# A change to a kernel

A Trainium2 kernel in raw Bass. Each change is traced through the code before it is run; then its result is given, and at the end why.

## The inputs

From the reference program:

~~~python
kernel_name = 'mk_sandwich_d1_jaxref_r8_7b3f67'
_drawn_inputs = setup_inputs
def setup_inputs(seed: int=0):
    np.random.seed(seed)
    _w = jnp.asarray
    def _L0_attn_setup():
        import jax, jax.numpy as jnp
        import numpy as np
        B, S, D, H, HD = (2, 256, 128, 16, 64)
        key = jax.random.key(seed)
        ks = jax.random.split(key, 5)
        sc = 1.0 / np.sqrt(D)
        return {'x': jax.random.normal(ks[0], (B, S, D), jnp.float32), 'Wq': jax.random.normal(ks[1], (D, H, HD), jnp.float32) * sc, 'bq': jnp.zeros((H, HD), jnp.float32), 'Wk': jax.random.normal(ks[2], (D, H, HD), jnp.float32) * sc, 'bk': jnp.zeros((H, HD), jnp.float32), 'Wv': jax.random.normal(ks[3], (D, H, HD), jnp.float32) * sc, 'bv': jnp.zeros((H, HD), jnp.float32), 'Wo': jax.random.normal(ks[4], (H, HD, D), jnp.float32) * (1.0 / np.sqrt(H * HD)), 'bo': jnp.zeros((D,), jnp.float32)}
    _L0_attn_in = _L0_attn_setup()
    def _L0_ffn_setup():
        import jax, jax.numpy as jnp
        import numpy as np
        D_MODEL, D_FF, RANK = (128, 512, 32)
        B, S = (4, 512)
        key = jax.random.key(seed)
        ks = jax.random.split(key, 7)
        return {'x': jax.random.normal(ks[0], (B, S, D_MODEL), dtype=jnp.float32), 'U1': jax.random.normal(ks[1], (D_MODEL, RANK), dtype=jnp.float32) * 0.02, 'V1': jax.random.normal(ks[2], (RANK, D_FF), dtype=jnp.float32) * 0.02, 'b1': jnp.zeros((D_FF,), dtype=jnp.float32), 'U2': jax.random.normal(ks[3], (D_FF, RANK), dtype=jnp.float32) * 0.02, 'V2': jax.random.normal(ks[4], (RANK, D_MODEL), dtype=jnp.float32) * 0.02, 'b2': jnp.zeros((D_MODEL,), dtype=jnp.float32)}
    _L0_ffn_in = _L0_ffn_setup()
    _d = {'L0_attn_x': _L0_attn_in['x'], 'L0_attn_Wq': _L0_attn_in['Wq'], 'L0_attn_bq': _L0_attn_in['bq'], 'L0_attn_Wk': _L0_attn_in['Wk'], 'L0_attn_bk': _L0_attn_in['bk'], 'L0_attn_Wv': _L0_attn_in['Wv'], 'L0_attn_bv': _L0_attn_in['bv'], 'L0_attn_Wo': _L0_attn_in['Wo'], 'L0_attn_bo': _L0_attn_in['bo'], 'L0_ffn_U1': _L0_ffn_in['U1'], 'L0_ffn_V1': _L0_ffn_in['V1'], 'L0_ffn_b1': _L0_ffn_in['b1'], 'L0_ffn_U2': _L0_ffn_in['U2'], 'L0_ffn_V2': _L0_ffn_in['V2'], 'L0_ffn_b2': _L0_ffn_in['b2']}
    _x0 = _d['L0_attn_x']
    _d['L0_attn_x'] = jax.random.normal(jax.random.fold_in(jax.random.key(seed), 1), (2, 2048, 128), dtype=_x0.dtype)
    del _x0
    return _d
def setup_inputs(seed=0):
    import zlib
    import numpy as np
    out = dict(_drawn_inputs(seed))
    spreads = {'L0_attn_bq': (0.0, 0.269),
     'L0_attn_bk': (0.0, 0.8),
     'L0_attn_bv': (0.0, 0.1),
     'L0_attn_bo': (0.0, 0.1),
     'L0_ffn_b1': (0.0, 0.408),
     'L0_ffn_b2': (0.0, 0.1)}
    factors = {'L0_ffn_U1': 8.0, 'L0_ffn_V1': 8.0, 'L0_ffn_U2': 3.36, 'L0_ffn_V2': 2.795}
    for name, (base, spread) in spreads.items():
        noise = np.random.default_rng([zlib.crc32(name.encode()), seed]).standard_normal(out[name].shape)
        drawn = base * np.exp(spread * noise) if base else spread * noise
        out[name] = jnp.asarray(drawn.astype(out[name].dtype))
    for name, factor in factors.items():
        out[name] = (out[name] * factor).astype(out[name].dtype)
    return out
~~~

## The kernel

This version passes the check below. Parts that the changes do not touch are left out, as marked.

~~~python
import concourse.bass as bass
from concourse import mybir
from contextlib import ExitStack
F32 = mybir.dt.float32
F32R = mybir.dt.float32r
ALU = mybir.AluOpType
ACT = mybir.ActivationFunctionType
AX = mybir.AxisListType
P = 128
B, S, D = 2, 2048, 128
H, HD = 16, 64
FF, RANK = 512, 32
EPS = 1e-5
PAIRS = H // 2
T = S // P
CH = 512
NC = S // CH
TC = CH // P
SCALE = float(HD) ** -0.5
UNITS = PAIRS * B
CHUNKS = UNITS * NC
STEPS = CHUNKS * T
DOUBLES = STEPS // 2
PER_CHUNK = T // 2
RING = 8
Q_RING = 4
SHARE, GROUP = 192, 4
LAST_SHARE = 384
LEAD = 22
# ... lines 30 to 47 stand in the diff
R1 = [469, 477, 485, 493, 501, 503, 508]
T1 = [470, 478, 486, 494, 502, 503, 508]
X1 = [471, 479, 487, 495, 503, 504, 509]
ST2 = [472, 480, 488, 496, 503, 505, 510]
R2 = [473, 481, 489, 497, 505, 506, 511]
# ... lines 53 to 59 left out
SPLIT = 3 * RANK
def keys_at(u, c, d):
    at = K_AT if u else FIRST_K_AT
    return (u + 1, at[c, d]) if (c, d) in at and u + 1 < UNITS else None
def keys_in(n):
    return keys_at(n // (PER_CHUNK * NC), n // PER_CHUNK % NC, n % PER_CHUNK) if n >= 0 else None
def values_at(u, c, d):
    if u == 0 and (c, d) in OWN_V_AT:
        return 0, *OWN_V_AT[c, d]
    at = V_AT if u else FIRST_V_AT
    return (u + 1, *at[c, d]) if (c, d) in at and u + 1 < UNITS else None
# ... lines 71 to 74 left out
def ffn_at(n, stage):
    return [g for g, at in enumerate(stage) if at == n]
def spare_banks():
    out = {}
    def use(*key):
        out[key] = f"r{len(out) % 3}"
    for n in range(DOUBLES):
        G, u, c, d = n // PER_CHUNK, n // (PER_CHUNK * NC), n // PER_CHUNK % NC, n % PER_CHUNK
        for st in (2 * n + LEAD, 2 * n + LEAD + 1):
            for h in range(2 if st < STEPS else 0):
                use("max", 2 * st + h)
        if keys_at(u, c, d):
            v, k = keys_at(u, c, d)
            use("K", v * NC + k)
        if values_at(u, c, d):
            v, t0, nt = values_at(u, c, d)
            use("V", v * T + t0)
        if d == Q_AT and G + 2 < CHUNKS:
# ... lines 93 to 98 stand in the diff
        if n == CENTRE_AT:
            use("U")
        for g in ffn_at(n, XT):
            use("xT", g)
        for g in ffn_at(n, P_AT):
            use("p", g)
        if d == L_AT and 0 < G <= CHUNKS - COLUMN_CHUNKS:
            use("L", G - 1)
        if n in COLUMNS_AT:
            use("L", COLUMNS_AT[n])
# ... lines 109 to 111 left out
    for k, key in enumerate(order):
        out[key] = ("r0", "r1", "r2", "o")[k % 4]
    return out
SPARE = spare_banks()
def build(nc, x, Wq, bq, Wk, bk, Wv, bv, Wo, bo, U1, V1, b1, U2, V2, b2, out):
    x_v = x.rearrange("b (t p) d -> p (b t) d", p=P)
    out_v = out.rearrange("b (t p) d -> p (b t) d", p=P)
    wq_v = Wq.rearrange("d (i h) k -> i d (h k)", h=2)
    wk_v = Wk.rearrange("d (i h) k -> i d (h k)", h=2)
    wv_v = Wv.rearrange("d (i h) k -> i d (h k)", h=2)
# ... lines 122 to 128 stand in the diff
            return ctx.enter_context(nc.sbuf_tensor(name, shape, dt))
        ident = sb("ident", [P, P])
        ones = sb("ones", [P, HD])
        m_all = sb("m_all", [P, 2, CH])
        xnT = sb("xnT", [P, B * S])
# ... lines 134 to 140 stand in the diff
        key_diff = sb("key_diff", [P, CH])
        kd_hi = sb("kd_hi", [P, 2, S], F32R)
        kd_lo = sb("kd_lo", [P, 2, S], F32R)
        q_hi = sb("q_hi", [P, Q_RING, CH], F32R)
        q_lo = sb("q_lo", [P, Q_RING, CH], F32R)
        v_sb = sb("v_sb", [P, 2, T, P])
        probs = sb("probs", [P, RING, 2, CH])
        total = sb("total", [P, 2, 2, CH])
        denom = sb("denom", [P, 2, CH])
# ... lines 150 to 163 left out
        bo_sb = sb("bo_sb", [P, D])
# ... lines 165 to 173 left out
        v2 = sb("v2", [P, D])
        b2r = sb("b2r", [P, D])
        xn = sb("xn", [P, 2, TC, D])
# ... lines 177 to 185 left out
        bank = {"s00": score_ps[0][:, 0, :], "s01": score_ps[0][:, 1, :], "s10": score_ps[1][:, 0, :],
                "s11": score_ps[1][:, 1, :], "r0": spare_ps[:, 0, :], "r1": spare_ps[:, 1, :], "r2": spare_ps[:, 2, :],
                "o": o_ps[:]}
        names = """half_ready ident_ready const_ready x_in0 x_in1 x_in2 x_in3 x_in4 x_in5 x_in6 x_in7 bo_in
            eps_added minus_mean stats_done mv_done rstd_done xn_done
# ... lines 191 to 202 stand in the diff
        f = {n: ctx.enter_context(nc.semaphore(n)) for n in f_names}
        g_in = [f["g_in0"], f["g_in1"]]
        out_dma = [f[f"out_dma{j}"] for j in range(4)]
        FFN_W_N = 16 * (3 + 3 + 1 + 1 + FF // P + 1)
# ... lines 207 to 209 left out
        hT = [v_sb[:, 0].rearrange("p t n -> p (t n)").rearrange("p (f n) -> p f n", f=FF // P),
# ... lines 211 to 223 left out
        def earlier_keys(c):
            if c == 0:
                return [(BACK, CH, key_flat[:, 0:BACK])]
            if c % 2:
                return [(0, CH, key_flat[:, BACK:BACK + CH])]
# ... lines 229 to 234 stand in the diff
        FIRST_V_BANK = "s10"
        FIRST_LATE_X = {13: 4, 15: 5, 17: 6, 18: 7}
        FIRST_MAX_BANKS = [("r0", "r1"), ("s00", "s01")] * (T // 2 + 1) + [("s10", "s11"), ("r0", "r1"), ("o", "r2"), ("r0", "r1")]
        def max_bank(n, h):
            return FIRST_MAX_BANKS[n][h] if n < LEAD else SPARE["max", 2 * n + h]
# ... lines 240 to 242 left out
        class Pe:
# ... lines 244 to 246 left out
            def take(self, name, kind, n):
                pe = self.pe
                was, k = self.user.get(name, (None, 0))
                if was == "xnT":
                    pe.wait_ge(s["xnT_done"], k + 1)
                elif was == "K" and k < NC:
                    pe.wait_ge(s["key_done"], k + 1)
                elif was == "Q" and k < 2:
                    pe.wait_ge(s["first_copied"], k + 1)
                elif was == "K":
                    pe.wait_ge(s["diff_done"], k + 1)
                elif was == "Q":
                    pe.wait_ge(s["q_split"], k - 1)
                elif was == "V":
                    pe.wait_ge(s["v_done"], k)
                elif was == "L":
                    pe.wait_ge(s["denom_copied"], k + 1)
                elif was == "Wo":
                    pe.wait_ge(s["y_done"], k + 1)
                elif was == "max":
                    pe.wait_ge(s["max_done"], k + 1)
                elif was == "o":
# ... lines 269 to 274 stand in the diff
                    pe.wait_ge(f["f_h"], k + 1)
                elif was is not None:
                    pe.wait_ge(f[{"xT": "f_xT", "p": "f_low", "q": "f_q", "z": "f_z"}[was]], k + 1)
                self.user[name] = (kind, n)
                return bank[name]
            def project_k(self, u, c, name=None):
                pe, b, slot = self.pe, u % B, u // B % 2
                ps = self.take(name or SPARE["K", u * NC + c], "K", u * NC + c)
                if c == 0:
                    pe.wait_ge(w_in[slot], W_DMA_N * (u // B // 2 + 1))
                if u < B:
                    pe.wait_ge(s["xnT_done"], u * NC + c + 1)
                cols = slice(b * S + c * CH, b * S + (c + 1) * CH)
                for h in range(2):
                    last = nc.tensor.matmul(ps[half(h), :], w_qkv[:, slot, 1, half(h)], xnT[:, cols], start=True, stop=True)
                last.then_inc(s["k_ps"], 1)
            def project_q(self, G, name=None):
                u, c = G // NC, G % NC
                b, slot = u % B, u // B % 2
                ps = self.take(name or SPARE["Q", G], "Q", G)
                cols = slice(b * S + c * CH, b * S + (c + 1) * CH)
                for h in range(2):
                    last = nc.tensor.matmul(ps[half(h), :], w_qkv[:, slot, 0, half(h)], xnT[:, cols], start=True, stop=True)
                last.then_inc(s["q_ps"], 1)
            def project_v(self, u, t0, nt, name=None):
                b, slot, at = u % B, u // B % 2, u * T + t0
                ps = self.take(name or SPARE["V", at], "V", at + nt)
                for t in range(nt):
                    for k in range(2):
                        at0 = b * S + (t0 + t) * P + k * HD
                        last = nc.tensor.matmul(ps[half(k), t * P:(t + 1) * P], xnT[:, at0:at0 + HD],
                                                w_qkv[:, slot, 2, :], start=True, stop=True)
                last.then_inc(s["v_ps"], nt)
            def max_pair(self, n):
                pe = self.pe
                G, qt, kc = max_step(n)
                u, b = G // NC, G // NC % B
                ps = [self.take(max_bank(n, h), "max", 2 * n + h) for h in range(2)]
# ... lines 313 to 316 left out
                for h in range(2):
                    last = nc.tensor.matmul(ps[h], q_hi[half(h), G % Q_RING, qt * P:(qt + 1) * P],
                                            k_hi[half(h), b, kc * CH:(kc + 1) * CH], start=True, stop=True)
                last.then_inc(s["max_ready"], 1)
            def scores(self, st):
                pe = self.pe
                G, kt, u, b, j = st // T, st % T, st // (T * NC), st // (T * NC) % B, st % 2
                if kt == 0 and G >= 2:
                    pe.wait_ge(s["q_split"], G - 1)
                elif kt == 0:
# ... lines 327 to 334 left out
                for h in range(2):
                    nc.tensor.matmul(score_ps[j][:, h, :], kd_hi[half(h), b, keys], q_hi[half(h), G % Q_RING, :],
                                     start=False, stop=False, skip_group_check=True)
                for h in range(2):
                    nc.tensor.matmul(score_ps[j][:, h, :], kd_hi[half(h), b, keys], q_lo[half(h), G % Q_RING, :],
                                     start=False, stop=False, skip_group_check=True)
                for h in range(2):
                    last = nc.tensor.matmul(score_ps[j][:, h, :], kd_lo[half(h), b, keys], q_hi[half(h), G % Q_RING, :],
                                            start=False, stop=True, skip_group_check=True)
                last.then_inc(s["score_ready"], 1)
            def values(self, st):
                pe = self.pe
                G, kt, u, b = st // T, st % T, st // (T * NC), st // (T * NC) % B
                if kt == 0:
                    self.take("o", "o", G)
                if u == 0 and kt % TC == 0:
                    pe.wait_ge(s["v_done"], kt + TC)
                elif st % (T * NC) == 0:
                    pe.wait_ge(s["v_done"], (u + 1) * T)
                pe.wait_ge(s["exp_done"], st + 1)
                for h in range(2):
                    last = nc.tensor.matmul(o_ps[half(h), :], v_sb[:, b, kt, half(h)], probs[:, st % RING, h, :],
                                            start=(kt == 0), stop=(kt == T - 1))
                last.then_inc(s["pv_done"], 1)
            def denominators(self, G):
                self.pe.wait_ge(s["sum_done"], (G + 1) * ADDS)
                self.pe.wait_ge(s["merge_done"], G + 1)
                ps = self.take(SPARE["L", G], "L", G)
                for h in range(2):
                    for k in range(2):
                        at = (2 * h + k) * 32
                        last = nc.tensor.matmul(ps[at:at + 32, 0:CH // 2], ones[:, 0:32],
                                                total[:, G % 2, h, k * (CH // 2):(k + 1) * (CH // 2)], start=True, stop=True)
                last.then_inc(s["denom_ps_ready"], 1)
            def column_denominators(self, G):
# ... lines 370 to 373 left out
                ps = self.take(SPARE["L", G], "L", G)
                for h in range(2):
                    for t in range(TC):
                        last = nc.tensor.matmul(ps[:, h * TC + t:h * TC + t + 1], total[:, G % 2, h, t * P:(t + 1) * P], ones[:, 0:1],
                                                start=True, stop=True)
                last.then_inc(s["denom_ps_ready"], 1)
            def head_projections(self, G):
                self.pe.wait_ge(s["o_copied"], G + 1)
                ps = [self.take(SPARE[f"Wo{h}", G], "Wo", G) for h in range(2)]
                for t in range(TC):
                    for h in range(2):
                        last = nc.tensor.matmul(ps[h][:, t * D:(t + 1) * D], o_sb[half(h), G % 2, t * P:(t + 1) * P],
                                                w_o[half(h), G // (B * NC) % 2, :], start=True, stop=True)
                last.then_inc(s["wo_ps_ready"], 1)
            def out_projection(self, G):
                self.pe.wait_ge(s["o_norm_done"], G + 1)
                ps = self.take(SPARE["Wo", G], "Wo", G)
                for t in range(TC):
                    for k in range(2):
                        at0 = t * P + k * HD
                        last = nc.tensor.matmul(ps[half(k), t * D:(t + 1) * D], o_sb[:, G % 2, at0:at0 + HD],
                                                w_o[:, G // (B * NC) % 2, :], start=True, stop=True)
                last.then_inc(s["wo_ps_ready"], 1)
            def transpose_x(self, g):
                ps = self.take(FIRST_XT_BANK[g], "xnT", g)
                self.pe.wait_ge(s["xn_done"], TC * (g + 1))
# ... lines 400 to 405 stand in the diff
                for k in range(2):
                    last = nc.tensor.matmul(ps[half(k), 0:SPLIT], ones[:], u1[:], start=True, stop=True)
                last.then_inc(f["f_u1_ps"], 1)
                self.user[SPARE["U",]] = "U", 0
            def xn_columns(self, g):
                self.pe.wait_ge(f["f_xn"], g + 1)
                ps = self.take(SPARE["xT", g], "xT", g)
                for t in range(TC):
                    last = nc.tensor.transpose(ps[:, t * P:(t + 1) * P], xn[:, g % 2, t, :], ident[:])
                last.then_inc(f["f_xT_ps"], 1)
            def low_rank(self, g):
# ... lines 417 to 419 left out
                ps = self.take(SPARE["p", g], "p", g)
                nc.tensor.matmul(ps[0:SPLIT, :], u1[:], xnT2[:, g % 2, :], start=True, stop=True).then_inc(f["f_p_ps"], 1)
            def hidden(self, g):
# ... lines 423 to 425 left out
                for k in range(FF // P):
                    ps = self.take(H_BANKS[k], "h", g * (FF // P) + k)
                    nc.tensor.matmul(ps, v1_split[:, k * P:(k + 1) * P], pT[g], start=True, stop=True).then_inc(f["f_h_ps"], 1)
            def second_rank(self, g):
                ps = self.take(SPARE["q", g], "q", g)
                for k in range(FF // P):
                    self.pe.wait_ge(f["f_h"], g * (FF // P) + k + 1)
                    last = nc.tensor.matmul(ps[k * RANK:(k + 1) * RANK, :], u2[:, k, :], hT[g % 2][:, k, :], start=True, stop=True)
                last.then_inc(f["f_q_ps"], 1)
            def outputs(self, g):
# ... lines 436 to 438 left out
                ps = self.take(SPARE["z", g], "z", g)
                for t in range(TC):
                    last = nc.tensor.matmul(ps[:, t * D:(t + 1) * D], q_parts[:, g % 2, t * P:(t + 1) * P], v2[:], start=True, stop=True)
                last.then_inc(f["f_z_ps"], 1)
        def pe_program(pe):
# ... lines 444 to 461 left out
            for n in range(7, LEAD):
# ... lines 463 to 465 left out
                if n == 10:
                    me.project_v(0, 0, TC, FIRST_V_BANK)
                if n in FIRST_LATE_X:
                    me.transpose_x(FIRST_LATE_X[n])
            for n in range(DOUBLES):
# ... lines 471 to 479 left out
                if values_at(u, c, d):
                    me.project_v(*values_at(u, c, d))
                if d == Q_AT and G + 2 < CHUNKS:
                    me.project_q(G + 2)
                if projected_at(G, d) is not None:
# ... lines 485 to 490 stand in the diff
                    me.xn_columns(g)
                for g in ffn_at(n, P_AT):
                    me.low_rank(g)
                if n:
# ... lines 495 to 534 left out
        def act_k(act, u, c, name=None):
            n = u * NC + c
            ps = bank[name or SPARE["K", n]]
# ... lines 538 to 540 left out
            nc.scalar.activation(k_hi[:, u % B, c * CH:(c + 1) * CH], ps, ACT.Identity,
                                 bias=b_qk[:, u // B % 2, 1:2]).then_inc(s["k_hi_done"], 1)
            if n >= 1:
                act.wait_ge(s["diff_done"], n)
            if c == 0:
                if u:
                    act.wait_ge(s["k_split"], n)
                nc.scalar.activation(key_diff[:, 0:BACK], ps[:, 0:BACK], ACT.Identity, bias=b_qk[:, u // B % 2, 1:2])
            nc.scalar.activation(key_f32[:, c % 2, :], ps, ACT.Identity, bias=b_qk[:, u // B % 2, 1:2]).then_inc(s["key_done"], 1)
        def act_k_high(act, u, c):
            n = u * NC + c
            act.wait_ge(s["diff_done"], n + 1)
# ... lines 553 to 558 stand in the diff
            if G >= Q_RING:
                act.wait_ge(s["score_ready"], (G - Q_RING + 1) * T)
            nc.scalar.activation(q_hi[:, G % Q_RING, :], ps, ACT.Identity,
                                 bias=b_qk[:, G // (B * NC) % 2, 0:1]).then_inc(s["q_hi_done"], 1)
        def act_seed(act, st):
# ... lines 564 to 566 left out
            elif st == 1:
# ... lines 568 to 571 left out
            nc.scalar.activation(score_ps[st % 2][:], m_all[:], ACT.Copy).then_inc(s["seed_done"], 1)
        def act_exp(act, st):
            act.wait_ge(s["score_ready"], st + 1)
            if st >= RING:
                was = st - RING
                G, kt = was // T, was % T
                act.wait_ge(s["pv_done"], was + 1)
                act.wait_ge(s["sum_done"], G * ADDS + max(kt, 1))
                act.wait_ge(s["part_done"], was // GROUP + 1)
            nc.scalar.activation(probs[:, st % RING], score_ps[st % 2][:], ACT.Exp, scale=SCALE).then_inc(s["exp_done"], 1)
        def act_o(act, G):
            act.wait_ge(s["pv_done"], (G + 1) * T)
            if G >= 2:
                act.wait_ge(s["wo_ps_ready"], G - 1)
            nc.scalar.activation(o_sb[:, G % 2], o_ps[:], ACT.Copy).then_inc(s["o_copied"], 1)
        def act_denom(act, G):
# ... lines 588 to 590 left out
            nc.scalar.activation(denom_4[:], bank[SPARE["L", G]][:, 0:CH // 2], ACT.Copy).then_inc(s["denom_copied"], 1)
        def act_t1(act, g):
            act.wait_ge(f["f_rs1"], g + 1)
            for t in range(TC):
                nc.scalar.activation(y_acc[:, g * TC + t, :], y_acc[:, g * TC + t, :], ACT.Identity,
                                     bias=ln_shift[:, g % 2, t:t + 1], scale=ln_rstd[:, g % 2, t:t + 1]).then_inc(f["f_t1"], 1)
        def act_xn_columns(act, g):
            if g == 0:
                act.wait_ge(f["ffn_w_in"], FFN_W_N)
                nc.scalar.activation(v1_split[:], v1_f32[:], ACT.Copy).then_inc(f["v1_high"], 1)
# ... lines 601 to 603 left out
            nc.scalar.activation(xnT2[:, g % 2, :], bank[SPARE["xT", g]], ACT.Copy).then_inc(f["f_xT"], 1)
        def act_low_rank(act, g):
            act.wait_ge(f["f_p_ps"], g + 1)
            act.wait_ge(s["score_ready"], (UNITS - 1) * NC * T)
            nc.scalar.activation(pT[g], bank[SPARE["p", g]][0:SPLIT, :], ACT.Copy).then_inc(f["f_p"], 1)
        def act_hidden(act, g):
            if g < 2:
                act.wait_ge(s["pv_done"], (UNITS - 1) * NC * T)
            else:
                act.wait_ge(f["f_q_ps"], g - 1)
            for k in range(FF // P):
                act.wait_ge(f["f_h_ps"], g * (FF // P) + k + 1)
                nc.scalar.activation(hT[g % 2][:, k, :], bank[H_BANKS[k]], ACT.Gelu_apprx_tanh, bias=b1c[:, k:k + 1]).then_inc(f["f_h"], 1)
        def act_second_rank(act, g):
# ... lines 618 to 620 left out
            nc.scalar.activation(q_parts[:, g % 2, :], bank[SPARE["q", g]], ACT.Copy).then_inc(f["f_q"], 1)
        def act_x(act, g):
            act.wait_ge(s["rstd_done"], g + 1)
            for t in range(TC):
                nc.scalar.activation(normalised_x(g)[:, t, :], y_acc[:, g * TC + t, :], ACT.Identity,
                                     bias=ln_shift[:, g, t:t + 1], scale=ln_rstd[:, g, t:t + 1]).then_inc(s["xn_done"], 1)
        def act_xnT(act, g):
            act.wait_ge(s["xnT_ps_ready"], g + 1)
            ps = bank[FIRST_XT_BANK[g]]
            nc.scalar.activation(xnT[:, g * CH:(g + 1) * CH], ps, ACT.Copy).then_inc(s["xnT_done"], 1)
        def act_copy_q(act, c, name):
            nc.scalar.activation(q_parts[:, c, :], bank[name], ACT.Identity, bias=b_qk[:, 0, 0:1]).then_inc(s["first_copied"], 1)
        def act_program(act):
# ... lines 634 to 642 left out
                if c + 1 < NC:
                    act_x(act, c + 1)
                act_k_high(act, 0, c - 1)
                act_k(act, 0, c, FIRST_K_BANK[c])
            act_q(act, 1, FIRST_Q_BANK[1])
# ... lines 648 to 653 stand in the diff
            act_xnT(act, 5)
            act_x(act, 7)
            act_xnT(act, 6)
            act_xnT(act, 7)
            act_seed(act, 0)
            act_seed(act, 1)
            for n in range(DOUBLES):
                G, u, c, d = n // PER_CHUNK, n // (PER_CHUNK * NC), n // PER_CHUNK % NC, n % PER_CHUNK
                last = n + 1 < DOUBLES and d == PER_CHUNK - 1
                act_exp(act, 2 * n)
                if last:
                    act_seed(act, 2 * n + 2)
# ... lines 666 to 671 stand in the diff
                    act_k_high(act, *keys_in(n - 1))
                if d == Q_AT and G + 2 < CHUNKS:
                    act_q(act, G + 2)
                for g in ffn_at(n, T1):
# ... lines 676 to 715 left out
        def normalise(dve, tiles, outs, slot, mv_sem, rstd_sem, out_sem, n):
            dve.wait_ge(mv_sem, n + 1)
            dve.wait_ge(rstd_sem, n + 1)
            for t in range(TC):
                nc.vector.tensor_scalar(outs[t], tiles[t], ln_mv[:, slot, t, 0:1], ln_rstd[:, slot, t:t + 1],
                                        ALU.subtract, ALU.mult).then_inc(out_sem, 1)
# ... lines 722 to 735 stand in the diff
            if n % T == 0 and h == 0 and G >= 2:
                dve.wait_ge(s["neg_max_done"], G - 1)
            nc.vector.reduce_max(max_part[:, G % 2, h, qt, kc:kc + 1], bank[max_bank(n, h)], AX.X).then_inc(s["max_done"], 1)
        def dve_neg_max(dve, G):
# ... lines 740 to 742 left out
            nc.vector.tensor_reduce(neg_max[:, G % 2, 0:2 * TC], max_part[:, G % 2].rearrange("p h q k -> p (h q) k"), AX.X, ALU.max,
                                    negate=True).then_inc(s["neg_max_done"], 1)
            dve.wait_ge(s["neg_max_done"], G + 1)
            if G >= 2:
                dve.wait_ge(s["m_out"], 64 * (G - 1))
            nc.vector.transpose(neg_rows[:, G % 2, :], neg_max[:, G % 2, :]).then_inc(s["neg_rows_done"], 1)
        def dve_k(dve, u, c, name=None):
            n = u * NC + c
            ps = bank[name or SPARE["K", n]]
            dve.wait_ge(s["key_done"], n + 1)
            dve.wait_ge(s["k_split"], n)
            for at, to, earlier in earlier_keys(c):
                ins = nc.vector.scalar_tensor_tensor(key_diff[:, at:to], ps[:, at:to], b_qk[:, u // B % 2, 1:2], earlier,
                                                     ALU.add, ALU.subtract)
            ins.then_inc(s["diff_done"], 1)
        def dve_q(dve, G, name=None):
            ps = bank[name or SPARE["Q", G]]
            dve.wait_ge(s["q_hi_done"], G + 1)
            nc.vector.scalar_tensor_tensor(q_lo[:, G % Q_RING, :], ps, b_qk[:, G // (B * NC) % 2, 0:1],
                                           q_hi[:, G % Q_RING, :].bitcast(F32), ALU.add, ALU.subtract).then_inc(s["q_split"], 1)
        def dve_part(dve, k):
# ... lines 764 to 767 left out
            at = k * GROUP % RING
            nc.vector.tensor_reduce(part_sum[:, k % (T // GROUP), 0:share(G)],
                                    probs[:, at:at + GROUP, 0, 0:share(G)].rearrange("p r n -> p n r"),
                                    AX.X, ALU.add).then_inc(s["part_done"], 1)
        def dve_merge(dve, G):
# ... lines 773 to 776 left out
            nc.vector.tensor_reduce(total[:, G % 2, 0, 0:share(G)], part_sum[:, 0:parts, 0:share(G)].rearrange("p g n -> p n g"),
                                    AX.X, ALU.add).then_inc(s["merge_done"], 1)
        def dve_last_tiles(dve):
            G = CHUNKS - 1
            so_far = total[:, G % 2, 0, 0:LAST_SHARE]
            for k in range(GROUP):
# ... lines 783 to 788 left out
                nc.vector.tensor_tensor(so_far, so_far, probs[:, st % RING, 0, 0:LAST_SHARE], ALU.add).then_inc(s["tile_added"], 1)
# ... lines 790 to 792 left out
        def norm(eng, G):
            eng.wait_ge(s["denom_dma"], 32 * (G + 1))
            eng.wait_ge(s["o_copied"], G + 1)
            eng.tensor_tensor(o_sb[:, G % 2], o_sb[:, G % 2], denom[:, G % 2], ALU.mult).then_inc(s["o_norm_done"], 1)
        def dve_y(dve, G):
            dve.wait_ge(s["wo_ps_ready"], G + 1)
            g = G // NC % B * NC + G % NC
# ... lines 800 to 806 stand in the diff
        def x1_tile(g):
            return y_acc[:, g * TC:(g + 1) * TC, :]
        def rows_of(tile):
            return [tile[:, t, :] for t in range(TC)]
        def dve_st1(dve, g):
            dve.wait_ge(s["y_done"], (PAIRS * B - B + g // NC) * NC + g % NC + 1)
# ... lines 813 to 815 left out
        def dve_centre(dve):
            dve.wait_ge(f["ffn_w_in"], FFN_W_N)
            dve.wait_ge(f["f_u1_ps"], 1)
            nc.vector.scalar_tensor_tensor(u1[:], bank[SPARE["U",]][:, 0:SPLIT], -1.0 / D, u1[:], ALU.mult, ALU.add).then_inc(f["f_u1"], 1)
# ... lines 820 to 831 left out
        def dve_x1(dve, g):
            dve.wait_ge(f["f_yn_late"], TC * (g - LATE_T1 + 1))
            dve.wait_ge(g_in[g % 2], 16 * (g // 2 + 1))
            nc.vector.tensor_tensor(x1_tile(g), x1_tile(g), xg[:, g % 2], ALU.add).then_inc(f["f_x1_late"], 1)
# ... lines 836 to 841 left out
        def over_rows(column):
            return column.unsqueeze(2).to_broadcast([P, TC, D])
        def dve_xn(dve, g):
# ... lines 845 to 847 left out
            nc.vector.tensor_tensor(xn[:, g % 2], x1_tile(g), over_rows(ln_rstd[:, 2 + g % 2, :]), ALU.mult).then_inc(f["f_xn"], 1)
        def dve_low(dve, g):
# ... lines 850 to 853 left out
            nc.vector.tensor_tensor(pT_low[g], bank[SPARE["p", g]][RANK:2 * RANK, :], pT_low[g].bitcast(F32),
                                    ALU.subtract).then_inc(f["f_low"], 1)
        def dve_z(dve, g):
# ... lines 857 to 859 left out
            nc.vector.tensor_tensor(z_tile(g), bank[SPARE["z", g]].rearrange("p (t d) -> p t d", t=TC),
                                    b2r[:].unsqueeze(1).to_broadcast([P, TC, D]), ALU.add).then_inc(f["f_z"], 1)
            dve.wait_ge(f["f_z"], g + 1)
            statistics(dve, rows_of(z_tile(g)), 4 + g, f["f_st3"], f["f_mv3"], g)
        def dve_out(dve, g):
            z = z_tile(g)
            dve.wait_ge(f["f_rs3"], g + 1)
            for t in range(TC):
                nc.vector.scalar_tensor_tensor(z[:, t, :], z[:, t, :], ln_rstd[:, 4 + g, t:t + 1], x1_tile(g)[:, t, :],
                                               ALU.mult, ALU.add).then_inc(f["f_out_late"], 1)
        def dve_columns(dve, G):
            dve.wait_ge(s["denom_ps_ready"], G + 1)
            nc.vector.reciprocal(recip_col[:, G % 2, :], bank[SPARE["L", G]][:, 0:2 * TC]).then_inc(s["denom_copied"], 1)
        def dve_head_y(dve, G):
# ... lines 874 to 876 left out
            for h in range(2):
                if h:
                    dve.wait_ge(s["y_half"], first + TC)
                for t in range(TC):
                    part = x1_tile(G // NC % B * NC + G % NC)[:, t, :]
                    ins = nc.vector.scalar_tensor_tensor(part, bank[SPARE[f"Wo{h}", G]][:, t * D:(t + 1) * D],
                                                         recip_col[:, G % 2, h * TC + t:h * TC + t + 1], part, ALU.mult, ALU.add)
# ... lines 884 to 886 left out
        def dve_program(dve):
            for g in range(NG):
                dve_x_statistics(dve, g)
            for n in range(LEAD):
                for h in range(2):
# ... lines 892 to 899 stand in the diff
                if more:
                    dve_max(dve, 2 * n + LEAD, 0)
                    dve_max(dve, 2 * n + LEAD, 1)
                for g in ffn_at(n, LOW):
# ... lines 904 to 908 left out
                if d == RECIP_AT and 0 < G <= CHUNKS - COLUMN_CHUNKS:
                    dve_recip(dve, G - 1)
                if more:
                    dve_max(dve, 2 * n + LEAD + 1, 0)
# ... lines 913 to 920 stand in the diff
                if d in part_at and (G or part_at[d] >= 0):
                    dve_part(dve, G * (T // GROUP) + part_at[d])
                if d == (0 if G == CHUNKS - 1 else MERGE_AT) and G:
                    dve_merge(dve, G - 1)
# ... lines 925 to 967 left out
        def pool_add(pool, st):
# ... lines 969 to 979 left out
            nc.gpsimd.tensor_tensor(others(total[:, G % 2], G), so_far, others(probs[:, st % RING], G), ALU.add).then_inc(s["sum_done"], 1)
        def first_diff(pool, c):
# ... lines 982 to 984 left out
            for at, to, earlier in earlier_keys(c):
                ins = nc.gpsimd.tensor_tensor(key_diff[:, at:to], key_f32[:, c % 2, at:to], earlier, ALU.subtract)
# ... lines 987 to 990 left out
        def pool_k_low(pool, u, c):
            pool.wait_ge(s["kd_hi_done"], u * NC + c + 1)
            cols = slice(c * CH, (c + 1) * CH)
            nc.gpsimd.tensor_tensor(kd_lo[:, u % B, cols], key_diff[:], kd_hi[:, u % B, cols].bitcast(F32), ALU.subtract).then_inc(s["k_split"], 1)
        def inverse_deviation(pool, slot, mv_ready, added, rstd_ready, n):
            pool.wait_ge(mv_ready, n + 1)
            nc.gpsimd.tensor_scalar(ln_var[:, slot, :], ln_mv[:, slot, :, 1], EPS, None, ALU.add).then_inc(added, 1)
            pool.wait_ge(added, n + 1)
            nc.gpsimd.tensor_tensor(ln_rstd[:, slot, :], ln_var[:, slot, :], minus_half[:], ALU.pow).then_inc(rstd_ready, 1)
        def pool_r1(pool, g):
# ... lines 1001 to 1003 left out
            elif g >= 2:
# ... lines 1005 to 1009 left out
            nc.gpsimd.tensor_scalar(ln_var[:, slot, :], ln_mv[:, slot, :, 1], EPS, None, ALU.add).then_inc(f["f_ep1"], 1)
            nc.gpsimd.tensor_scalar(ln_shift[:, slot, :], ln_mv[:, slot, :, 0], -1.0, None, ALU.mult).then_inc(f["f_nm1"], 1)
# ... lines 1012 to 1014 left out
            nc.gpsimd.tensor_tensor(ln_shift[:, slot, :], ln_shift[:, slot, :], ln_rstd[:, slot, :], ALU.mult).then_inc(f["f_rs1"], 1)
        def pool_x1(pool, g):
# ... lines 1017 to 1021 left out
            nc.gpsimd.tensor_tensor(x1_tile(g), x1_tile(g), xg[:, g % 2], ALU.add).then_inc(f["f_x1"], 1)
# ... lines 1023 to 1026 left out
        def pool_r3(pool, g):
            inverse_deviation(pool, 4 + g, f["f_mv3"], f["f_ep3"], f["f_rs3"], g)
        def pool_scale(pool, g):
            pool.wait_ge(f["f_rs3"], g + 1)
            nc.gpsimd.tensor_tensor(z_tile(g), z_tile(g), over_rows(ln_rstd[:, 4 + g, :]), ALU.mult).then_inc(f["f_zn"], 1)
# ... lines 1032 to 1037 stand in the diff
            nc.gpsimd.memset(ident[:], 0.0).then_inc(s["ident_ready"], 1)
            pool.wait_ge(s["ident_ready"], 1)
            nc.gpsimd.affine_select(out=ident[:], in_=ident[:], compare_op=ALU.not_equal, fill=1.0, base=0,
                                    pattern=[[-1, P]], channel_multiplier=1).then_inc(s["const_ready"], 1)
            nc.gpsimd.memset(ones[:], 1.0).then_inc(s["const_ready"], 1)
            nc.gpsimd.memset(neg_max[:], 0.0).then_inc(s["const_ready"], 1)
            def first_rstd(g):
                slot = g
                pool.wait_ge(s["mv_done"], g + 1)
                nc.gpsimd.tensor_scalar(ln_var[:, slot, :], ln_mv[:, slot, :, 1], EPS, None, ALU.add).then_inc(s["eps_added"], 1)
                nc.gpsimd.tensor_scalar(ln_shift[:, slot, :], ln_mv[:, slot, :, 0], -1.0, None, ALU.mult).then_inc(s["minus_mean"], 1)
# ... lines 1049 to 1051 left out
                nc.gpsimd.tensor_tensor(ln_shift[:, slot, :], ln_shift[:, slot, :], ln_rstd[:, slot, :], ALU.mult).then_inc(s["rstd_done"], 1)
# ... lines 1053 to 1059 left out
                first_diff(pool, c)
                if c == 2:
                    first_rstd(5)
            first_low_q(pool, 1)
# ... lines 1064 to 1069 stand in the diff
                    norm(pool, G - 1)
                for g in ffn_at(n, X1):
                    pool_x1(pool, g)
                for g in ffn_at(n, R1):
                    pool_r1(pool, g)
# ... lines 1075 to 1097 left out
        def weights(queue, i):
            if i >= 2:
                done = (i - 1) * B * NC
                queue.wait_ge(s["k_split"], done)
                queue.wait_ge(s["q_split"], done - 2)
                queue.wait_ge(s["v_done"], done * TC)
                queue.wait_ge(s["wo_ps_ready"], done)
# ... lines 1105 to 1111 stand in the diff
            sp.wait_ge(s["neg_rows_done"], G + 1)
            if G >= 2:
                sp.wait_ge(m_dma[G % 2], 16 * (G // 2))
            for b in range(P // 32):
                sp.dma_start(m_dram[G % 2, :, b * 32:(b + 1) * 32], neg_rows[b * 32:b * 32 + 2 * TC, G % 2, :]).then_inc(s["m_out"], 16)
        def sp_m_back(sp, G):
# ... lines 1118 to 1120 left out
            sp.dma_start(m_all[:].rearrange("p h n -> p (h n)"),
                         m_dram[G % 2].rearrange("r n -> (r n)").partition_broadcast(P)).then_inc(m_dma[G % 2], 16)
        def sp_denom_out(sp, G):
            sp.wait_ge(s["denom_copied"], G + 1)
            sp.dma_start(denom_col[:], denom_4[0:P:32, :]).then_inc(s["col_dma"], 16)
        def sp_denom_back(sp, G):
            sp.wait_ge(s["recip_done"], G + 1)
            sp.dma_start(denom_dram.rearrange("h (p n) -> (h p) n", p=HD), denom_col[:]).then_inc(s["scratch_dma"], 16)
# ... lines 1129 to 1134 stand in the diff
            thirds = [slice(k * RANK, (k + 1) * RANK) for k in range(3)]
            for k in thirds:
                sp.dma_start(u1[:, k], U1).then_inc(f["ffn_w_in"], 16)
                sp.dma_start(v1_f32[k, :], V1).then_inc(f["ffn_w_in"], 16)
            sp.dma_start(b1c[:], b1.rearrange("(f p) -> p f", p=P), allow_slow_non_contiguous=True).then_inc(f["ffn_w_in"], 16)
# ... lines 1140 to 1142 left out
            sp.dma_start(b2r[:], b2.partition_broadcast(P)).then_inc(f["ffn_w_in"], 16)
# ... lines 1144 to 1151 left out
                sp.wait_ge(f["f_out"], g + 1)
            else:
                sp.wait_ge(f["f_out_late"], TC * (g - FIN + 1))
            sp.dma_start(out_v[:, g * TC:(g + 1) * TC, :], z_tile(g)).then_inc(out_dma[g % 4], 16)
        def sp_program(sp):
# ... lines 1157 to 1162 stand in the diff
                G, u, c, d = n // PER_CHUNK, n // (PER_CHUNK * NC), n // PER_CHUNK % NC, n % PER_CHUNK
                if u % B == 0 and c == 2 and d == WEIGHTS_AT and u // B + 1 < PAIRS:
                    weights(sp, u // B + 1)
                if n == DOUBLES - 2 * NC * PER_CHUNK:
                    sp_ffn_weights(sp)
# ... lines 1168 to 1215 left out
~~~

## The check

Each version is built for the chip and then run in the instruction-level simulator with its race detector on. The run must end, and the outputs must be finite and agree with the reference within bounds. A version can fail by a data race, a semaphore race, a deadlock, NaN or inf, wrong values, a read of memory that it has not written, or a refusal by the build. The simulator fills memory that was never written with NaN and refuses most reads of bytes that still belong to an earlier tile.

## Change 1, to the kernel above

~~~diff
--- before.py
+++ after.py
@@ -30,18 +30,19 @@
 BACK = 2 * P
 ADDS = T - 1
 K_AT = {(0, 4): 0, (1, 0): 1, (1, 4): 2, (2, 0): 3}
-V_AT = {(0, 7): (0, 2), (1, 7): (2, 2), (2, 4): (4, 2), (2, 7): (6, 2), (3, 0): (8, 3), (3, 4): (11, 3), (3, 7): (14, 2)}
+V_AT = {(0, 6): (0, 4), (1, 6): (4, 4), (2, 6): (8, 4), (3, 6): (12, 4)}
 MERGE_AT, L_AT, DENOM_OUT_AT, RECIP_AT, NEG_MAX_AT, NORM_AT = 2, 3, 4, 5, 4, 7
 Q_AT, M_OUT_AT, M_BACK_AT = 2, 4, 5
 PART_AT = {3: 0, 5: 1, 6: 2, 1: -1}
 WO_AT = 1
+BIAS_AT = 3
 COLUMN_CHUNKS = 3
 COLUMNS_AT = {8 * (CHUNKS - 2) + 3: CHUNKS - 3, 8 * (CHUNKS - 1) + 1: CHUNKS - 2}
 HEADS_AT = {8 * (CHUNKS - 2) + 5: CHUNKS - 3, 8 * (CHUNKS - 1) + 2: CHUNKS - 2}
 LAST_PART_AT = {0: -1, 2: 0, 4: 1, 6: 2}
 WEIGHTS_AT = 2
 FIRST_K_AT = {(1, 0): 0, (1, 4): 1, (2, 0): 2, (2, 4): 3}
-FIRST_V_AT = {(2, 7): (0, 4), (3, 0): (4, 4), (3, 4): (8, 4), (3, 7): (12, 4)}
+FIRST_V_AT = {(1, 6): (0, 4), (2, 6): (4, 4), (3, 4): (8, 4), (3, 6): (12, 4)}
 OWN_V_AT = {(0, 0): (4, 4), (0, 1): (8, 4), (0, 2): (12, 4)}
 NG = B * NC
 ST1 = [468, 476, 484, 492, 500, 502, 507]
@@ -93,6 +94,8 @@
             use("Q", G + 2)
         if projected_at(G, d) is not None:
             use("Wo", projected_at(G, d))
+        if n == BIAS_AT:
+            use("bias")
         if n in HEADS_AT:
             use("Wo0", HEADS_AT[n])
             use("Wo1", HEADS_AT[n])
@@ -122,7 +125,8 @@
     wo_v = Wo.rearrange("(i h) k m -> i (h k) m", h=2)
     bq_v = bq.rearrange("(i h) k -> i (h k)", h=2)
     bk_v = bk.rearrange("(i h) k -> i (h k)", h=2)
-    bv_v = bv.rearrange("(i h) k -> i (h k)", h=2)
+    bv_v = bv.rearrange("(i h) k -> (h k) i", h=2)
+    wo_rows = Wo.rearrange("(i h) k m -> (h k) i m", h=2)
     ctx = ExitStack()
     with ctx:
         def sb(name, shape, dt=F32):
@@ -134,7 +138,7 @@
         y_acc = sb("y_acc", [P, B * T, D])
         w_qkv = sb("w_qkv", [P, 2, 3, P])
         b_qk = sb("b_qk", [P, 2, 2])
-        b_v = sb("b_v", [P, 2, P])
+        b_v = sb("b_v", [P, PAIRS])
         w_o = sb("w_o", [P, 2, D])
         k_hi = sb("k_hi", [P, 2, S], F32R)
         key_f32 = sb("key_f32", [P, 2, CH])
@@ -191,12 +195,12 @@
             xnT_ps_ready xnT_done first_copied first_split w_in0 w_in1 k_ps q_ps v_ps k_hi_done key_done diff_done kd_hi_done q_hi_done k_split q_split v_done
             m_out m_dma0 m_dma1 seed_done score_ready exp_done pv_done sum_done part_done merge_done tile_added denom_ps_ready
             denom_copied col_dma recip_done scratch_dma recip_col_done y_half denom_dma o_copied o_norm_done wo_ps_ready y_done max_ready max_done
-            neg_max_done neg_rows_done""".split()
+            neg_max_done neg_rows_done bias_in bias_scaled bias_ps bias_done""".split()
         s = {n: ctx.enter_context(nc.semaphore(n)) for n in names}
         x_in = [s[f"x_in{g}"] for g in range(NG)]
         w_in = [s["w_in0"], s["w_in1"]]
         m_dma = [s["m_dma0"], s["m_dma1"]]
-        W_DMA_N = 7 * 16
+        W_DMA_N = 6 * 16
         f_names = """v1_high v1_split f_low f_u1_ps f_u1 f_wst f_wmv f_wc f_ep1 f_nm1 f_ep2 f_ep3 ffn_w_in g_in0 g_in1 f_st1 f_mv1 f_rs1 f_t1 f_yn_late f_x1 f_x1_late f_st2 f_mv2
             f_rs2 f_xn f_xT_ps f_xT f_p_ps f_p f_h_ps f_h f_q_ps f_q f_z_ps f_z f_st3 f_mv3 f_rs3 f_zn f_out f_out_late
             out_dma0 out_dma1 out_dma2 out_dma3""".split()
@@ -229,6 +233,7 @@
             return [(0, BACK, key_flat[:, 2 * CH - BACK:2 * CH]), (BACK, CH, key_flat[:, 0:BACK])]
         def half(h):
             return slice(h * HD, (h + 1) * HD)
+        bias_rows = denom[:].rearrange("p h (i m) -> p (h i) m", m=D)
         FIRST_XT_BANK = ["o", "s10"] * 2 + ["o"] * 4
         FIRST_K_BANK = ["s11", "r2"] * 2
         FIRST_Q_BANK = ["r2", "s11"]
@@ -269,6 +274,8 @@
                     pe.wait_ge(s["o_copied"], k + 1)
                 elif was == "exp":
                     pe.wait_ge(s["exp_done"], k + 1)
+                elif was == "bias":
+                    pe.wait_ge(s["bias_done"], 1)
                 elif was == "U":
                     pe.wait_ge(f["f_u1"], 1)
                 elif was == "h":
@@ -400,6 +407,12 @@
                 for t in range(TC):
                     last = nc.tensor.transpose(ps[:, t * P:(t + 1) * P], normalised_x(g)[:, t, :], ident[:])
                 last.then_inc(s["xnT_ps_ready"], 1)
+            def bias(self):
+                self.pe.wait_ge(s["bias_scaled"], 4)
+                ps = self.take(SPARE["bias",], "bias", 0)
+                for k in range(2):
+                    last = nc.tensor.matmul(ps[half(k), 0:D], ones[:], bias_rows[:, 0, :], start=True, stop=True)
+                last.then_inc(s["bias_ps"], 1)
             def centre(self):
                 self.pe.wait_ge(f["ffn_w_in"], FFN_W_N)
                 ps = self.take(SPARE["U",], None, 0)
@@ -485,6 +498,8 @@
                     me.out_projection(projected_at(G, d))
                 if n in HEADS_AT:
                     me.head_projections(HEADS_AT[n])
+                if n == BIAS_AT:
+                    me.bias()
                 if n == CENTRE_AT:
                     me.centre()
                 for g in ffn_at(n, XT):
@@ -553,6 +568,13 @@
             if u >= 2 and c == 0:
                 act.wait_ge(s["score_ready"], (u - 1) * NC * T)
             nc.scalar.activation(kd_hi[:, u % B, c * CH:(c + 1) * CH], key_diff[:], ACT.Copy).then_inc(s["kd_hi_done"], 1)
+        def act_v(act, u, t0, nt, name=None):
+            at = u * T + t0
+            act.wait_ge(s["v_ps"], at + nt)
+            if u >= 2 and t0 == 0:
+                act.wait_ge(s["pv_done"], (u - 1) * NC * T)
+            nc.scalar.activation(v_sb[:, u % B, t0:t0 + nt, :].rearrange("p t n -> p (t n)"), bank[name or SPARE["V", at]][:, 0:nt * P],
+                                 ACT.Copy).then_inc(s["v_done"], nt)
         def act_q(act, G, name=None):
             ps = bank[name or SPARE["Q", G]]
             act.wait_ge(s["q_ps"], G + 1)
@@ -648,6 +670,7 @@
             act_copy_q(act, 1, FIRST_Q_BANK[1])
             act_k_high(act, 0, NC - 1)
             act_x(act, 4)
+            act_v(act, 0, 0, TC, FIRST_V_BANK)
             act_x(act, 5)
             act_xnT(act, 4)
             act_x(act, 6)
@@ -666,6 +689,8 @@
                 act_exp(act, 2 * n + 1)
                 if last:
                     act_seed(act, 2 * n + 3)
+                if values_at(u, c, d):
+                    act_v(act, *values_at(u, c, d))
                 if keys_at(u, c, d):
                     act_k(act, *keys_at(u, c, d))
                 if keys_in(n - 1):
@@ -722,14 +747,10 @@
         def dve_x_statistics(dve, g):
             dve.wait_ge(x_in[g], 16)
             statistics(dve, [y_acc[:, g * TC + t, :] for t in range(TC)], g, s["stats_done"], s["mv_done"], g)
-        def dve_v(dve, u, t0, nt, name=None):
-            at = u * T + t0
-            dve.wait_ge(s["v_ps"], at + nt)
-            if u >= 2 and t0 == 0:
-                dve.wait_ge(s["pv_done"], (u - 1) * NC * T)
-            nc.vector.tensor_tensor(v_sb[:, u % B, t0:t0 + nt, :],
-                                    bank[name or SPARE["V", at]][:, 0:nt * P].rearrange("p (t n) -> p t n", t=nt),
-                                    b_v[:, u // B % 2, :].unsqueeze(1).to_broadcast([P, nt, P]), ALU.add).then_inc(s["v_done"], nt)
+        def dve_bias(dve):
+            dve.wait_ge(s["bo_in"], 16)
+            dve.wait_ge(s["bias_ps"], 1)
+            nc.vector.tensor_tensor(bo_sb[:], bank[SPARE["bias",]][:, 0:D], bo_sb[:], ALU.add).then_inc(s["bias_done"], 1)
         def dve_max(dve, n, h):
             G, qt, kc = max_step(n)
             dve.wait_ge(s["max_ready"], n + 1)
@@ -800,7 +821,7 @@
             part = y_acc[:, g * TC:(g + 1) * TC, :]
             so_far = part
             if G < B * NC:
-                dve.wait_ge(s["bo_in"], 16)
+                dve.wait_ge(s["bias_done"], 1)
                 dve.wait_ge(s["xn_done"], TC * (g + 1))
                 so_far = bo_sb[:].unsqueeze(1).to_broadcast([P, TC, D])
             nc.vector.tensor_tensor(part, bank[SPARE["Wo", G]].rearrange("p (t n) -> p t n", t=TC), so_far, ALU.add).then_inc(s["y_done"], 1)
@@ -892,8 +913,6 @@
                     dve_max(dve, n, h)
                 if n == T - 1:
                     dve_neg_max(dve, 0)
-                if n == T:
-                    dve_v(dve, 0, 0, TC, FIRST_V_BANK)
             for n in range(DOUBLES):
                 G, u, c, d = n // PER_CHUNK, n // (PER_CHUNK * NC), n // PER_CHUNK % NC, n % PER_CHUNK
                 more = 2 * n + LEAD < STEPS
@@ -913,8 +932,8 @@
                     dve_max(dve, 2 * n + LEAD + 1, 1)
                 if d == NEG_MAX_AT and G + 1 < CHUNKS:
                     dve_neg_max(dve, G + 1)
-                if values_at(u, c, d):
-                    dve_v(dve, *values_at(u, c, d))
+                if n == BIAS_AT:
+                    dve_bias(dve)
                 if projected_at(G, d) is not None:
                     dve_y(dve, projected_at(G, d))
                 part_at = LAST_PART_AT if G == CHUNKS - 1 else PART_AT
@@ -1032,6 +1051,13 @@
         def pool_out(pool, g):
             pool.wait_ge(f["f_zn"], g + 1)
             nc.gpsimd.tensor_tensor(z_tile(g), z_tile(g), x1_tile(g), ALU.add).then_inc(f["f_out"], 1)
+        def pool_bias(pool):
+            pool.wait_ge(s["bias_in"], 32)
+            nc.gpsimd.tensor_tensor(bias_rows, bias_rows, b_v[:].unsqueeze(2).to_broadcast([P, PAIRS, D]), ALU.mult).then_inc(s["bias_scaled"], 1)
+            for k, count in enumerate((4, 2, 1)):
+                pool.wait_ge(s["bias_scaled"], k + 1)
+                nc.gpsimd.tensor_tensor(bias_rows[:, 0:count, :], bias_rows[:, 0:count, :], bias_rows[:, count:2 * count, :],
+                                        ALU.add).then_inc(s["bias_scaled"], 1)
         def pool_program(pool):
             nc.gpsimd.memset(minus_half[:], -0.5).then_inc(s["half_ready"], 1)
             pool.wait_ge(s["half_ready"], 1)
@@ -1064,6 +1090,7 @@
             pool_k_low(pool, 0, NC - 1)
             first_rstd(6)
             first_rstd(7)
+            pool_bias(pool)
             for n in range(DOUBLES):
                 G, u, c, d = n // PER_CHUNK, n // (PER_CHUNK * NC), n // PER_CHUNK % NC, n % PER_CHUNK
                 if d == NORM_AT and 0 < G <= CHUNKS - COLUMN_CHUNKS:
@@ -1105,7 +1132,7 @@
             j = i % 2
             for dst, src in ((w_qkv[:, j, 1, :], wk_v[i]), (b_qk[:, j, 1:2], bk_v[i].unsqueeze(1)),
                              (w_qkv[:, j, 0, :], wq_v[i]), (b_qk[:, j, 0:1], bq_v[i].unsqueeze(1)),
-                             (w_qkv[:, j, 2, :], wv_v[i]), (b_v[:, j, :], bv_v[i].partition_broadcast(P)),
+                             (w_qkv[:, j, 2, :], wv_v[i]),
                              (w_o[:, j, :], wo_v[i])):
                 queue.dma_start(dst, src).then_inc(w_in[j], 16)
         def sp_m_out(sp, G):
@@ -1129,6 +1156,8 @@
             sp.wait_ge(s["scratch_dma"], 16 * (G + 1))
             if G >= 2:
                 sp.wait_ge(s["o_norm_done"], G - 1)
+            elif G == 0:
+                sp.wait_ge(s["bias_ps"], 1)
             for h in range(2):
                 sp.dma_start(denom[half(h), G % 2, :], denom_dram[h].partition_broadcast(HD)).then_inc(s["denom_dma"], 16)
         def sp_ffn_weights(sp):
@@ -1157,6 +1186,8 @@
             for g in range(NG):
                 sp.dma_start(y_acc[:, g * TC:(g + 1) * TC, :], x_v[:, g * TC:(g + 1) * TC, :]).then_inc(x_in[g], 16)
             sp.dma_start(bo_sb[:], bo.partition_broadcast(P)).then_inc(s["bo_in"], 16)
+            sp.dma_start(bias_rows, wo_rows).then_inc(s["bias_in"], 16)
+            sp.dma_start(b_v[:], bv_v, allow_slow_non_contiguous=True).then_inc(s["bias_in"], 16)
             sp_m_out(sp, 0)
             sp_m_back(sp, 0)
             for n in range(DOUBLES):
~~~

### Trace

**Step 1, the hunks in order.**
- Tables: `V_AT`, `FIRST_V_AT` change; `BIAS_AT = 3` is new.
- `spare_banks`: a `("bias",)` use at n=3, after Wo.
- Views: `bv_v` becomes `(h k) i`; `wo_rows` is `(h k) i m`.
- `b_v` becomes `[P, 8]`; four semaphores are added; `W_DMA_N` is 96; `bias_rows` views `denom`.
- `take` gains a "bias" branch; PE gains `bias()`.
- `act_v` replaces `dve_v`; `dve_bias` is added; `dve_y` waits on `bias_done`.
- Pool gains `pool_bias`; SP loads lose `b_v`; `sp_denom_back`'s second half waits on `bias_ps` at G=0; two DMAs are added.

**Step 2, arithmetic.** Is dropping bv from V legitimate? Each head's output is sum(p·v)/sum(p), so a constant bv[h] passes through unchanged and contributes bv[h]@Wo[h] to every row. The whole sum over 16 heads is added once, through `bo_sb`, under `if G < B * NC`, the first pair's 8 chunks. The column path scales the unbiased head by its reciprocal and accumulates onto `part`, which already holds the bias. Values agree.

**Step 3, shapes.** `denom` is [128,2,512]; `"p h (i m) -> p (h i) m"` with m=128 gives [128,8,128]. `wo_rows`: h stride 64·128, k stride 128, so (h k) is one dimension of 128; i=8, m=128. `bv_v`: (h k) step 1, i step 128, shape [128,8], matching `b_v`. Its non-contiguous last dimension carries the same flag as the `b1c` load. Partition p=(h,k), row i holds Wo[2i+h,k,:] and b_v[p,i] holds bv[2i+h,k]. The indices match.

**Step 4, Pool chain.** The multiply runs after `bias_in` ≥ 32, the full total of two DMAs of 16. It raises `bias_scaled` to 1. Trips: count 4 waits 1, raises to 2; count 2 waits 2, raises to 3; count 1 waits 3, raises to 4. Rows 0:count and count:2count are disjoint. All operands are SBUF, so GpSimd may use them. PE waits for 4.

**Step 5, PE bias.** `ones[:]` [128,64] against `bias_rows[:, 0, :]` [128,128] gives [64,128] in each half. Two matmuls with start=True go to different quadrants, so neither clears the other's bits. Is `ones` written first? n=3 precedes the first denominators at n=11, so this is an earlier use. The Pool memset precedes `pool_bias` on Pool, and each core works through its share in order, so `bias_scaled` at 4 implies the memset finished.

**Step 6, bias bank.** `use("bias")` stores key `("bias",)`, and `SPARE["bias",]` is that tuple. At n=3 the uses are four maxes and then bias; three uses back is a max of the same iteration. DVE serves both max pairs before `dve_bias`, so there is no cycle. `dve_bias` reads one PSUM input and one SBUF input, waits `bo_in` 16 and `bias_ps` 1, and raises `bias_done`. The next taker waits `bias_done` ≥ 1, and `dve_y` waits for it before reading `bo_sb`.

**Step 7, `denom` reuse.** Could the chunk 0 or 1 broadcast overwrite `bias_rows` early? At G=0 SP waits `bias_ps` ≥ 1, which follows the whole Pool chain and the PE reads. G=1 writes `denom[:, 1]` with no bias wait of its own, but SP has already passed the G=0 wait. `norm` waits `denom_dma`, later than that. Ordered.

**Step 8, weights.** The list now has six DMAs: wk, bk, wq, bq, wv, wo; 6·16 = 96. The refill still waits `v_done` ≥ `done * TC`: for i=2, 32, which is units 0 and 1, already projected.

**Step 9, the early `act_v(0, 0, 4, "s10")`.** ACT waits `v_ps` ≥ 4, raised by PE at prologue n=10. Does PE need anything later on ACT before that? `s10` was last xnT 3, needing `xnT_done` 4; late transposes start at n=13, and `act_x(5)` is wanted only at n=15. DVE maxes through n=10 need no later ACT work. `max_pair(18)` takes s10 and waits `v_done` 4. No cycle. Where `normalised_x` lives is left out; an overlap with `v_sb` cannot be read from the print.

**Step 10, steady `act_v`.** OWN tiles: n=0 tiles 4–7, n=1 tiles 8–11, n=2 tiles 12–15. `values(4)` needs `v_done` 8, from ACT's trip 0; `values(8)` needs 12 and `values(12)` 16. Unit 1 lands at n=14, 22, 28, 30, totals 20, 24, 28, 32; `values(64)` needs 32 and is not issued before n=32. Its xnT columns are covered by K at n=8, 12, 16, 20, each waiting `xnT_done`. Later units use d=6 in c=0..3, 4·4 = 16 tiles; K c=0 at d=4 has waited for the weights.

**Step 11, ACT cycles.** ACT in trip n waits for PE's `project_v` of trip n. Is something PE needs first queued behind it? PE lines 471–479 and part of `act_seed` are left out. However, `act_q` stands directly after the same region and waits for `project_q`, which PE issues after `project_v`; nothing but K and V work stands between. At n=2 both orders are V then Q. No trip has both K and V: K is at d=0 or 4 with c≤2, V at d=6, (3,4) or n=0..2. At d=6 the V bank's earlier user is a max, released by DVE; in the following trip a max waits `v_done`, raised by then on ACT without needing that max. The inserted use only rotates names; reuse remains three uses back.

**Step 12, `v_sb` and lost waits.** `act_v` waits `pv_done` ≥ (u−1)·64 at t0=0: unit 2 waits 64, unit 15 waits 896. Later tiles follow on ACT. `dve_v`'s waits (`v_ps`, `pv_done`) move intact, and ACT is the only incrementer of `v_done`. ACT reads PSUM and writes fp32 SBUF legally, with [P, nt·128] on both sides.

**Step 13, space.** `b_v` shrinks; four semaphores are added.

**Step 14, weighing.** No printed line shows a fault. The riskiest access is the temporary life of `bias_rows` inside `denom`, closed by `sp.wait_ge(s["bias_ps"], 1)` at G=0 before either half is reused. The remaining doubt is the moved `act_v` against unseen PE and aliasing lines. The forecast is a pass.

Verdict before the run: it passes the check (chance of passing: 84 in 100).

### Result

The version passed the check. It also gave the right result on a Trainium2 chip.

## Why change 1 passed

A near version deadlocked:

~~~text
DeadlockException: Deadlock detected!
simulate(): machine quiescent with 9 timeline(s) still parked — deadlock:
  Core 0: PE waits for DVE, DVE waits for PE.
  Core 0: PE is stuck at I-18191 (EventSemaphore, just before kernel.py:325): bias_done (Sem165) is 0 and must be >= 1. DVE I-11761 (TensorTensor, kernel.py:753) would add 1, but comes 5 instructions after I-11752, where DVE is stuck.
  Core 0: DVE is stuck at I-11752 (TensorReduce, kernel.py:759): max_ready (Sem158) is 31 and must be >= 32. PE I-18193 (Matmult, kernel.py:325) would add 1, but comes 2 instructions after I-18191, where PE is stuck; 992 more instructions would add to it.
[cut]
~~~

From that version to this one:

~~~diff
--- before.py
+++ after.py
@@ -933,5 +933,5 @@
                 if d == NEG_MAX_AT and G + 1 < CHUNKS:
                     dve_neg_max(dve, G + 1)
-                if n == BIAS_AT + 1:
+                if n == BIAS_AT:
                     dve_bias(dve)
                 if projected_at(G, d) is not None:
~~~

The place most open to a break is the bias bank's reuse. At n=3 `spare_banks` draws keys max 56 to 59 and then `use("bias")`. Trip 4 draws its maxima first, so if nothing not printed adds a key after the bias at n=3, the next keys are max 60, 61 and 62. The cycle has three banks, so max 62, the first half of step 31, takes the bias bank. Its `take` runs `pe.wait_ge(s["bias_done"], 1)`.

`if n == BIAS_AT:` puts `dve_bias` in trip 3, behind the maxima of step 29 at the latest. DVE then needs `max_ready` of no more than 30, which PE reaches without waiting for `bias_done`.

The near version ran `dve_bias` in trip 4, behind `dve_max(dve, 2 * n + LEAD + 1, 0)`, which is step 31. Its message fits: PE waits for `bias_done` 0 to reach 1, and the DVE TensorReduce I-11752 waits for `max_ready` 31 to reach 32, with the adder I-11761 behind it. Each in-order queue held the increment the other needed.

The deciding rule comes from the code and the message: a consumer must precede, on its engine, any wait for work that reuses its bank. The skill pages support it, as VectorE is strict FIFO and matmuls run in program order. The simulator and the chip both passed this version.

The trace in hindsight. The forecast was right. Step 6 decided it, but only in part: "The next taker waits `bias_done` ≥ 1" never finds that taker, step 31 in trip 4, nor places it against `dve_bias`. Its reason, "DVE serves both max pairs before `dve_bias`", covers entry to the bank and not its release. Step 11 is false in "reuse remains three uses back": the keys in `order` are dealt over `("r0", "r1", "r2", "o")[k % 4]`, four uses back from the fifth key of `order` on. The run settles that no deadlock arises there. Steps 9 and 11 left open `normalised_x` and PE lines that are not printed; the simulator and chip passes show no harm from them. The other counts checked hold: 96, the four `bias_scaled` levels, the `v_done` totals 20 to 32, and `pv_done` 64 and 896.

To carry over. When a one-off use is inserted into a rotating PSUM bank list, find the next key that gets the same bank and the trip that takes it. Then check that the engine draining the bank does so before its own first wait on that taker's work.
